# A change to a kernel

A Trainium2 kernel in Tile for eight cores. Each change is traced through the code before it is run; then its result is given, and at the end why.

## The inputs

From the reference program:

~~~python
kernel_name = 'mk_prb_d1_jaxref_r4_85c1eb'
~~~

The reference program's inputs, by name, type and shape, before any split over the cores:

~~~text
L0_attn_x: bfloat16 [4, 512, 512]
L0_attn_w_in: bfloat16 [512, 2320]
L0_attn_conv_w: bfloat16 [1280, 4]
L0_attn_conv_b: bfloat16 [1280]
L0_attn_dt_bias: bfloat16 [16]
L0_attn_A_log: bfloat16 [16]
L0_attn_D: bfloat16 [16]
L0_attn_norm_w: bfloat16 [1024]
L0_attn_w_out: bfloat16 [1024, 512]
L0_ffn_W1: bfloat16 [2048, 512]
L0_ffn_W2: bfloat16 [512, 2048]
L0_ffn_W3: bfloat16 [2048, 512]
~~~

## The kernel

This version passes the check below.

~~~python
import numpy as np
import ml_dtypes
import concourse.bass as bass
from concourse import mybir
from concourse.replica_groups import PhysicalAddress, get_dma_mask_from_physical, logical_to_physical_core_id
ACT = mybir.ActivationFunctionType
ALU = mybir.AluOpType
BF = mybir.dt.bfloat16
F32 = mybir.dt.float32
GROUPS = [list(range(8))]
ALL = ("core_a", "core_b", "hbm")
def input_shard_spec():
    return {
        "L0_attn_x": (("core_a", "core_b"), "hbm", None),
        "L0_ffn_W1": (ALL, None),
        "L0_ffn_W2": (ALL, None),
        "L0_ffn_W3": (ALL, None),
    }
def _hadamard(n):
    h = np.array([[1.0]], dtype=np.float32)
    while h.shape[0] < n:
        h = np.block([[h, h], [h, -h]])
    return h.astype(np.float32)
def _route(arm, rank):
    src = logical_to_physical_core_id(arm.logical, 0, trn_type="TRN2")
    dst = logical_to_physical_core_id(arm.logical - arm.logical % 8 + rank, 0, trn_type="TRN2")
    pa = PhysicalAddress.from_phys(dst)
    return dict(pid=pa.pnc, routing_id=pa.rid, dma_engine_mask=get_dma_mask_from_physical(src, dst))
def kernel(tc, ins, outs):
    nc = tc.nc
    x_d = ins["L0_attn_x"]
    w_in = ins["L0_attn_w_in"]
    conv_w = ins["L0_attn_conv_w"]
    conv_b = ins["L0_attn_conv_b"]
    dt_bias = ins["L0_attn_dt_bias"]
    A_log = ins["L0_attn_A_log"]
    D_d = ins["L0_attn_D"]
    norm_w = ins["L0_attn_norm_w"]
    w_out = ins["L0_attn_w_out"]
    W1 = ins["L0_ffn_W1"]
    W2 = ins["L0_ffn_W2"]
    W3 = ins["L0_ffn_W3"]
    out = outs[0]
    ti = np.arange(128)
    had = _hadamard(128)
    tab = np.concatenate([np.eye(128), ti[:, None] <= ti[None, :], ti[:, None] > ti[None, :], had], axis=1)
    tab_d = nc.inline_tensor(tab.astype(ml_dtypes.bfloat16), "fftab")
    from contextlib import ExitStack
    st = ExitStack()
    with st:
        P1 = st.enter_context(tc.sbuf_pool(name="p1", bufs=1))
        W = st.enter_context(tc.sbuf_pool(name="wk", bufs=3))
        SG = st.enter_context(tc.sbuf_pool(name="sg", bufs=6))
        PM = st.enter_context(tc.psum_pool(name="pm", bufs=1))
        PT = st.enter_context(tc.psum_pool(name="pt", bufs=1))
        def sb(shape, dt, name, tag=None):
            return P1.tile(shape, dt, name=name, tag=tag or name)
        turn = {"mm": [1, 2, 3, 4, 5], "tr": [0, 1]}
        def bank(kind):
            turn[kind].append(turn[kind].pop(0))
            return "%s%d" % (kind, turn[kind][-1])
        def mm_tile(tag=None):
            return PM.tile([128, 512], F32, name="mm", tag=tag or bank("mm"))
        def tr_tile():
            return PT.tile([128, 8, 128], BF, name="tr", tag=bank("tr"))
        ENG = mybir.EngineType
        wrm = sb([128, 128], BF, "wrm")
        nc.vector.memset(wrm[:], 0.0)
        xt = sb([128, 2, 512], BF, "xt")
        for c in range(2):
            nc.sync.dma_start(out=xt[:, c, :], in_=x_d[0, c * 128:(c + 1) * 128, :])
        sm = sb([10, 768], BF, "sm")
        nc.scalar.dma_start(out=sm[:, 0:512], in_=conv_w[:, :].rearrange("(b p) k -> b (p k)", p=128))
        ctab = sb([128, 512], BF, "ctab")
        nc.scalar.dma_start(out=ctab[:], in_=tab_d[:, :])
        nc.scalar.preload_act_table_set("natural_log_exp_and_others")
        nc.scalar.dma_start(out=sm[:, 512:640], in_=conv_b[:].rearrange("(b p) -> b p", p=128))
        dtb = sb([1, 16], BF, "dtb")
        nc.gpsimd.dma_start(out=dtb[:], in_=dt_bias[:].unsqueeze(0))
        alog = sb([128, 16], BF, "alog")
        nc.gpsimd.dma_start(out=alog[:], in_=A_log[:].partition_broadcast(128))
        nc.vector.memset(sm[:, 640:768], 0.0)
        nc.gpsimd.dma_start(out=sm[0:8, 640:768], in_=norm_w[:].rearrange("(b p) -> b p", p=128))
        wi = sb([128, 4, 2320], BF, "wi")
        wv = w_in[:, :].rearrange("(k p) e -> p k e", p=128)
        nc.sync.dma_start(out=wi[:, :, 2048:2320], in_=wv[:, :, 2048:2320])
        w1n = sb([128, 2, 512], BF, "w1n")
        nc.sync.dma_start(out=w1n[:], in_=W1[:, :].rearrange("(b p) d -> p b d", p=128))
        w3n = sb([128, 2, 512], BF, "w3n")
        nc.sync.dma_start(out=w3n[:], in_=W3[:, :].rearrange("(b p) d -> p b d", p=128))
        nc.sync.dma_start(out=wi[:, :, 1024:1536], in_=wv[:, :, 1024:1536])
        nc.sync.dma_start(out=wi[:, :, 1536:2048], in_=wv[:, :, 1536:2048])
        w2n = sb([64, 2048], BF, "w2n")
        wo = sb([128, 8, 512], BF, "wo")
        eps = sb([128, 4], F32, "eps")
        nc.vector.memset(eps[:], 1e-5)
        mv = sb([128, 3, 2], F32, "mv")
        nc.vector.memset(mv[:], 1.0)
        xh = sb([4, 512], BF, "xh")
        hf = sb([128, 1], F32, "hf")
        with tc.collective(replica_groups=GROUPS, shared_outs=[xh[:]], sems=1, stream="h") as cc:
            for arm in tc.SwitchCoreId([ENG.Pool], n=128):
                rank = arm.logical % 8
                nc.gpsimd.memset(hf[:], float(rank & 1))
                cc.remote_dma(xh[:], xt[124:128, 1, :], remote_sem=cc.sems[0], **_route(arm, rank ^ 1))
            cc.wait_inc(cc.sems[0], 16, acquire=[xh[:]])
        sh = sb([128, 1024], BF, "sh")
        ev = sb([128, 2, 8, 512], BF, "ev")
        wa = [sb([128, 8, 1024], BF, "wa%d" % i) for i in range(3)]
        def opened(outs, sems, stream):
            cm = tc.collective(replica_groups=GROUPS, shared_outs=[o[:] for o in outs], sems=sems, stream=stream)
            return cm, cm.__enter__()
        cm, cc = opened(wa[0:2], 2, "w")
        idb = ctab[:, 0:128]
        Tb = ctab[:, 128:256]
        Ub = ctab[:, 256:384]
        Hb = ctab[:, 384:512]
        Ob = sb([1, 128], BF, "Ob")
        nc.vector.memset(Ob[:], 1.0)
        Of = sb([128, 128], BF, "Of")
        nc.vector.memset(Of[:], 1.0)
        Dbc = sb([128, 16], BF, "Dbc")
        nc.gpsimd.dma_start(out=Dbc[:], in_=D_d[:].partition_broadcast(128))
        mhalf = sb([128, 4], F32, "mhalf")
        nc.vector.memset(mhalf[:], -0.5)
        def hv(ap):
            return ap.rearrange("p (h e) -> p h e", e=64)
        st.enter_context(tc.manual_schedule(engines={ENG.PE, ENG.Activation, ENG.DVE, ENG.Pool}))
        psm = mm_tile("mm0")
        def warm(n):
            for _ in range(n):
                nc.tensor.matmul(psm[:, 384:512], lhsT=wrm[:], rhs=wrm[:], start=True, stop=True)
        st6 = sb([128, 3, 6], F32, "st6")
        lnv = sb([128, 3], F32, "lnv")
        rstd = sb([128, 3], F32, "rstd")
        xn = sb([128, 2, 512], BF, "xn")
        xnh = sb([4, 512], BF, "xnh")
        def rstd_of(c, n):
            nc.scalar.activation(lnv[0:n, c:c + 1], mv[0:n, c, 1:2], ACT.Ln, bias=eps[0:n, 0:1])
            nc.scalar.activation(rstd[0:n, c:c + 1], lnv[0:n, c:c + 1], ACT.Exp, scale=-0.5)
        for c in range(2):
            nc.vector.bn_stats(st6[:, c, :], xt[:, c, :])
            nc.vector.bn_aggr(mv[:, c, :], st6[:, c, :])
            rstd_of(c, 128)
        warm(30)
        trs = tr_tile()
        tv = trs[:].rearrange("p a b -> p (a b)")
        cwv = sm[:, 0:512].rearrange("b (p k) -> b k p", k=4)
        for k in range(4):
            nc.tensor.transpose(tv[:, k * 10:(k + 1) * 10], cwv[:, k, :], idb[0:10, 0:10])
        cbc = sb([128, 50], F32, "cbc")
        warm(6)
        xnT = sb([128, 4, 260], BF, "xnT")
        trx = []
        for c in range(2):
            nc.vector.tensor_scalar(xn[:, c, :], xt[:, c, :], mv[:, c, 0:1], rstd[:, c:c + 1],
                                    ALU.subtract, ALU.mult)
            if c == 0:
                nc.vector.tensor_copy(cbc[:, 0:40], tv[:, 0:40])
            tr = tr_tile()
            for k in range(4):
                nc.tensor.transpose(tr[:, k, :], xn[:, c, k * 128:(k + 1) * 128], idb)
            warm(2)
            trx.append(tr)
        nc.vector.tensor_copy(xnT[:, :, 4:132], trx[0][:, 0:4, :])
        nc.scalar.copy(xnT[:, :, 132:260], trx[1][:, 0:4, :])
        nc.vector.bn_stats(st6[0:4, 2, :], xh[:])
        nc.vector.bn_aggr(mv[0:4, 2, :], st6[0:4, 2, :])
        A128 = sb([128, 16], F32, "A128")
        nc.scalar.activation(A128[:], alog[:], ACT.Exp)
        rstd_of(2, 4)
        for c in range(2):
            o = psm[:, c * 16:(c + 1) * 16]
            for k in range(4):
                nc.tensor.matmul(o, lhsT=xnT[:, k, 4 + c * 128:132 + c * 128], rhs=wi[:, k, 2304:2320],
                                 start=(k == 0), stop=False)
            nc.tensor.matmul(o, lhsT=Ob[0:1, :], rhs=dtb[0:1, :], start=False, stop=True)
            if c == 0:
                warm(2)
        dtr = sb([128, 32], F32, "dtr")
        nc.vector.tensor_copy(dtr[:], psm[:, 0:32])
        dab = sb([128, 32], F32, "dab")
        nc.scalar.activation(dab[:], dtr[:], ACT.Abs)
        nc.scalar.activation(dab[:], dab[:], ACT.Exp, scale=-1.0)
        nc.scalar.activation(dab[:], dab[:], ACT.Ln, bias=1.0)
        nc.vector.tensor_scalar(xnh[:], xh[:], mv[0:4, 2, 0:1], rstd[0:4, 2:3], ALU.subtract, ALU.mult)
        mine = sb([128, 3, 1024], BF, "mine")
        w1a, w3a, w2a = wa
        w2v = w2a[:].rearrange("p r (j d) -> p r j d", d=64)
        xp = sb([128, 10, 260], BF, "xp")
        def wprep(i):
            src = (w1n, w3n)[i]
            tr = tr_tile()
            for k in range(4):
                for b in range(2):
                    nc.tensor.transpose(tr[:, 2 * k + b, :], src[:, b, k * 128:(k + 1) * 128], idb)
            return tr[:].rearrange("p a b -> p (a b)")
        pj = {}
        def pmain(b):
            pj[b] = mm_tile()
            for k in range(4):
                nc.tensor.matmul(pj[b][:, 4:260], lhsT=wi[:, k, 1024 + b * 128:1152 + b * 128], rhs=xnT[:, k, 4:260],
                                 start=(k == 0), stop=(k == 3))
        def phalo(b):
            for k in range(4):
                nc.tensor.matmul(pj[b][:, 0:4], lhsT=wi[:, k, 1024 + b * 128:1152 + b * 128], rhs=xnT[:, k, 0:4],
                                 start=(k == 0), stop=(k == 3))
        def pevac(b, act):
            (nc.scalar.copy if act else nc.vector.tensor_copy)(xp[:, b, :], pj[b][:, 0:260])
        def proj(b, act=True):
            pj[b] = mm_tile()
            for k in range(4):
                nc.tensor.matmul(pj[b][:, 0:260], lhsT=wi[:, k, 1024 + b * 128:1152 + b * 128], rhs=xnT[:, k, :],
                                 start=(k == 0), stop=(k == 3))
            pevac(b, act)
        t1 = wprep(0)
        nc.scalar.copy(mine[:, 0, :], t1)
        pmain(8)
        trh = PM.tile([128, 8, 128], BF, name="trh", tag=bank("mm"))
        for k in range(4):
            nc.tensor.transpose(trh[:, k, 0:4], xnh[:, k * 128:(k + 1) * 128], idb[0:4, 0:4])
        nc.tensor.transpose(trh[:, 5, 0:10], sm[:, 512:640], idb[0:10, 0:10])
        nc.tensor.transpose(trh[:, 4, 0:10], sm[:, 640:768], idb[0:10, 0:10])
        t3 = wprep(1)
        rr = sb([128, 2, 512], BF, "rr")
        dt = sb([128, 2, 16], F32, "dt")
        dtf = dt[:].rearrange("p c h -> p (c h)")
        nc.vector.scalar_tensor_tensor(dtf, dtr[:], 0.0, dab[:], ALU.max, ALU.add)
        nc.vector.tensor_scalar(xnT[:, :, 0:4], trh[:, 0:4, 0:4], hf[:], None, ALU.mult)
        dtA = sb([128, 2, 16], F32, "dtA")
        nc.vector.scalar_tensor_tensor(dtA[:], dt[:], -1.0,
                                       A128[:].unsqueeze(1).to_broadcast([128, 2, 16]), ALU.mult, ALU.mult)
        dtAf = dtA[:].rearrange("p c h -> p (c h)")
        nw = sb([128, 10], F32, "nw")
        dtAp = sb([128, 32, 2], BF, "dtAp")
        nc.vector.tensor_copy(dtAp[:], dtAf.unsqueeze(2).to_broadcast([128, 32, 2]))
        phalo(8)
        pevac(8, True)
        nc.scalar.copy(mine[:, 1, :], t3)
        proj(9)
        R = sb([128, 2, 16, 128], BF, "R")
        Lm = sb([128, 2, 16, 128], BF, "Lm")
        def mkR(c, h0, n):
            (nc.gpsimd if c else nc.vector).tensor_tensor(
                R[:, c, h0:h0 + n, :].rearrange("p h (e t) -> p h e t", t=2),
                Tb.rearrange("p (e t) -> p e t", t=2).unsqueeze(1).to_broadcast([128, n, 64, 2]),
                dtAp[:, c * 16 + h0:c * 16 + h0 + n, :].unsqueeze(2).to_broadcast([128, n, 64, 2]), ALU.mult)
        mkR(0, 0, 8)
        inc0 = cc.remote_dma_broadcast_einops(wa[0][:], mine[:, 0, :], remote_sem=cc.sems[0], repeat="R p f -> S p R f")
        mkR(1, 0, 8)
        nc.vector.tensor_copy(nw[:], trh[:, 4, 0:10])
        nc.vector.tensor_copy(cbc[:, 40:50], trh[:, 5, 0:10])
        def expL(c, g):
            pm = mm_tile()
            nc.tensor.matmul(pm[:], lhsT=Ub, rhs=R[:, c, 4 * g:4 * g + 4, :].rearrange("p h l -> p (h l)"),
                             start=True, stop=True)
            nc.scalar.activation(Lm[:, c, 4 * g:4 * g + 4, :].rearrange("p h l -> p (h l)"), pm[:], ACT.Exp)
        decp = sb([128, 96, 2], BF, "decp")
        dtp = sb([128, 32, 2], BF, "dtp")
        ddp = sb([128, 32, 2], BF, "ddp")
        cd1 = decp[:, 48:64, :]
        cdp = decp[:, 32:48, :]
        elp = decp[:, 64:96, :]
        xc = sb([128, 10, 256], BF, "xc")
        accb = sb([128, 8, 256], BF, "accb")
        slot = {0: 0, 2: 2, 4: 4, 8: 6}
        def conv_dve(b0):
            T = P1.tile([128, 4, 2, 256], BF, name="T", tag=("t", "tmp")[b0 in (2, 4)])
            for k in range(4):
                for i in range(2):
                    b = b0 + i
                    nc.vector.tensor_scalar(T[:, k, i, :], xp[:, b, 1 + k:257 + k],
                                            cbc[:, k * 10 + b:k * 10 + b + 1],
                                            None if k else cbc[:, 40 + b:41 + b], ALU.mult,
                                            ALU.bypass if k else ALU.add)
            return b0, T
        def conv_sum(b0, T):
            Tf = T[:].rearrange("p k i l -> p (k i l)")
            nc.vector.tensor_tensor(Tf[:, 0:1024], Tf[:, 0:1024], Tf[:, 1024:2048], ALU.add)
            nc.vector.tensor_tensor(accb[:, slot[b0]:slot[b0] + 2, :].rearrange("p i l -> p (i l)"), Tf[:, 0:512],
                                    Tf[:, 512:1024], ALU.add)
        def conv_pool(b):
            acc = P1.tile([128, 256], F32, name="acc%d" % b, tag="acc%d" % b)
            tp = P1.tile([128, 256], F32, name="tapp", tag="tapp")
            for k in range(4):
                cw = cbc[:, k * 10 + b:k * 10 + b + 1].to_broadcast([128, 256])
                nc.gpsimd.tensor_tensor((tp if k else acc)[:], xp[:, b, 1 + k:257 + k], cw, ALU.mult)
                if k:
                    nc.gpsimd.tensor_tensor(acc[:], acc[:], tp[:], ALU.add)
            return acc[:]
        def silu(*blocks):
            for b in blocks:
                nc.scalar.activation(xc[:, b, :], acc[b], ACT.Silu, bias=cbc[:, 40 + b:41 + b])
        acc = {}
        mkR(0, 8, 8)
        proj(0, False)
        expL(0, 0)
        proj(1, False)
        proj(2)
        expL(0, 1)
        nc.vector.tensor_copy(dtp[:], dtf.unsqueeze(2).to_broadcast([128, 32, 2]))
        proj(3)
        expL(0, 2)
        inc1 = cc.remote_dma_broadcast_einops(wa[1][:], mine[:, 1, :], remote_sem=cc.sems[1], repeat="R p f -> S p R f")
        cc.wait_inc(cc.sems[0], inc0, acquire=[wa[0][:]])
        cc.wait_inc(cc.sems[1], inc1, acquire=[wa[1][:]])
        cm.__exit__(None, None, None)
        cm, cc = opened([sh], 1, "s")
        mkR(1, 8, 8)
        conv_sum(*conv_dve(0))
        nc.tensor.matmul(psm[:, 32:64], lhsT=Ub, rhs=dtAp[:, :, 0], start=True, stop=True)
        nc.tensor.matmul(psm[:, 64:96], lhsT=Of[:], rhs=dtAp[:, :, 0], start=True, stop=True)
        nc.tensor.matmul(psm[:, 96:128], lhsT=Tb, rhs=dtAp[:, :, 0], start=True, stop=True)
        nc.scalar.activation(decp[:], psm[:, 32:128].unsqueeze(2).to_broadcast([128, 96, 2]), ACT.Exp)
        turn["mm"].append(0)
        expL(0, 3)
        proj(6)
        acc[6] = conv_pool(6)
        proj(4)
        expL(1, 0)
        nc.scalar.dma_start(out=wi[:, :, 0:1024], in_=wv[:, :, 0:1024])
        nc.scalar.dma_start(out=w2n[:], in_=W2[:, :])
        nc.scalar.dma_start(out=wo[:], in_=w_out[:, :].rearrange("(b p) d -> p b d", p=128))
        proj(5)
        expL(1, 1)
        conv_sum(*conv_dve(2))
        proj(7)
        acc[7] = conv_pool(7)
        expL(1, 2)
        expL(1, 3)
        nc.scalar.preload_act_table_set("silu_and_others")
        conv_sum(*conv_dve(8))
        zs = sb([128, 2, 1024], BF, "zs")
        zp = {}
        def zact(c, j):
            nc.scalar.activation(zs[:, c, j * 512:(j + 1) * 512], zp[c, j][:], ACT.Silu)
        def zproj(c, j, later=False):
            pm = mm_tile()
            for k in range(4):
                nc.tensor.matmul(pm[:], lhsT=xnT[:, k, 4 + c * 128:132 + c * 128],
                                 rhs=wi[:, k, j * 512:(j + 1) * 512], start=(k == 0), stop=(k == 3))
            zp[c, j] = pm
            if not later:
                zact(c, j)
        Xt = sb([128, 2, 1024], BF, "Xt")
        Xd = sb([128, 2, 1024], BF, "Xd")
        Xdd = sb([128, 2, 1024], BF, "Xdd")
        stf = sb([128, 1024], BF, "stf")
        tmp = sb([128, 1024], BF, "tmpb", "w1n")
        stb = sb([128, 1024], BF, "stb", "w3n")
        sout = sb([128, 1024], BF, "sout")
        DX = sb([128, 2, 1024], BF, "DX")
        def skip(j):
            js = slice(j * 512, (j + 1) * 512)
            nc.gpsimd.tensor_tensor(
                DX[:, :, js].rearrange("p c (h e) -> p c h e", e=64),
                Xt[:, :, js].rearrange("p c (h e) -> p c h e", e=64),
                Dbc[:, 8 * j:8 * j + 8].unsqueeze(1).unsqueeze(3).to_broadcast([128, 2, 8, 64]), ALU.mult)
        def xtok(j):
            tr = tr_tile()
            for c in range(2):
                for b in range(4):
                    nc.tensor.transpose(tr[:, 4 * c + b, :], xc[:, 4 * j + b, c * 128:(c + 1) * 128], idb)
            def evac():
                (nc.scalar.copy if j else nc.vector.tensor_copy)(Xt[:, :, j * 512:(j + 1) * 512], tr[:].rearrange("p (c b) e -> p c (b e)", c=2))
            return evac
        def scale_tok(dst, j, f):
            for c in range(2):
                js = slice(j * 512, (j + 1) * 512)
                nc.vector.tensor_tensor(
                    dst[:, c, js].rearrange("p (h e t) -> p h e t", h=8, t=2),
                    Xt[:, c, js].rearrange("p (h e t) -> p h e t", h=8, t=2),
                    f[:, c * 16 + 8 * j:c * 16 + 8 * j + 8, :].unsqueeze(2).to_broadcast([128, 8, 32, 2]), ALU.mult)
        def state(j):
            js = slice(j * 512, (j + 1) * 512)
            pa = mm_tile()
            nc.tensor.matmul(pa[:], lhsT=Btok[:, 0, :], rhs=Xdd[:, 0, js], start=True, stop=True)
            pb = mm_tile()
            nc.tensor.matmul(pb[:], lhsT=Btok[:, 1, :], rhs=Xdd[:, 1, js], start=True, stop=True)
            nc.scalar.copy(stf[:, js], pa[:])
            nc.scalar.copy(stb[:, js], pb[:])
            nc.vector.tensor_tensor(tmp[:, js].rearrange("p (h e t) -> p h e t", h=8, t=2),
                                    stf[:, js].rearrange("p (h e t) -> p h e t", h=8, t=2),
                                    cd1[:, 8 * j:8 * j + 8, :].unsqueeze(2).to_broadcast([128, 8, 32, 2]), ALU.mult)
            nc.vector.tensor_tensor(sout[:, js], tmp[:, js], stb[:, js], ALU.add)
        def silu_dve(b0, n):
            i0 = slot[b0]
            nc.scalar.activation(xc[:, b0:b0 + n, :], accb[:, i0:i0 + n, :], ACT.Silu)
        Btok = sb([128, 2, 128], BF, "Btok")
        Gm = sb([128, 2, 128], BF, "Gm")
        def gram():
            pg = mm_tile()
            for c in range(2):
                nc.tensor.matmul(pg[:, c * 128:(c + 1) * 128], lhsT=xc[:, 8, c * 128:(c + 1) * 128],
                                 rhs=xc[:, 9, c * 128:(c + 1) * 128], start=True, stop=True)
            tr = tr_tile()
            for c in range(2):
                nc.tensor.transpose(tr[:, c, :], xc[:, 8, c * 128:(c + 1) * 128], idb)
            def evac():
                nc.vector.tensor_tensor(Gm[:], pg[:, 0:256].rearrange("p (c l) -> p c l", c=2),
                                        Tb.unsqueeze(1).to_broadcast([128, 2, 128]), ALU.mult)
                nc.vector.tensor_copy(Btok[:], tr[:, 0:2, :])
            return evac
        def mkM(c):
            (nc.vector, nc.gpsimd)[c].tensor_tensor(Lm[:, c, :, :], Lm[:, c, :, :],
                                                    Gm[:, c, :].unsqueeze(1).to_broadcast([128, 16, 128]), ALU.mult)
        hT = sb([128, 16, 256], BF, "hT", "R")
        sgs, ups = {}, {}
        def ffn_mm(r, w):
            pp = mm_tile()
            for i in range(2):
                for k in range(4):
                    nc.tensor.matmul(pp[:, i * 256:(i + 1) * 256],
                                     lhsT=w[:, r, k * 256 + i * 128:k * 256 + i * 128 + 128],
                                     rhs=xnT[:, k, 4:260], start=(k == 0), stop=(k == 3))
            return pp
        def gate(r):
            pp = ffn_mm(r, w1a)
            sgs[r] = SG.tile([128, 512], BF, name="sg", tag="sg")
            nc.scalar.activation(sgs[r][:], pp[:], ACT.Silu)
        def up(r):
            pp = ffn_mm(r, w3a)
            ups[r] = W.tile([128, 512], BF, name="up", tag="up")
            nc.scalar.copy(ups[r][:], pp[:])
        def hmul(r):
            nc.vector.tensor_tensor(hT[:, 2 * r:2 * r + 2, :].rearrange("p a b -> p (a b)"), ups[r][:], sgs[r][:],
                                    ALU.mult)
        S0 = sh
        S1 = sb([128, 1024], BF, "S1")
        y = sb([128, 2, 1024], BF, "y", "w2n")
        t = sb([128, 2, 1024], BF, "t")
        ssq = sb([128, 2], F32, "ssq")
        rs2 = sb([128, 2], F32, "rs2")
        junk = sb([128, 1024], BF, "junk", "ta")
        yT = sb([128, 8, 256], BF, "yT", "Xdd")
        yo = sb([128, 2, 1024], BF, "yo", "tmp")
        yl = sb([128, 2, 1024], BF, "yl", "xp")
        def yoff(c):
            for j in range(2):
                js = slice(j * 512, (j + 1) * 512)
                pm = mm_tile()
                nc.tensor.matmul(pm[:], lhsT=xc[:, 9, c * 128:(c + 1) * 128], rhs=(S0, S1)[c][:, js],
                                 start=True, stop=True)
                nc.scalar.copy(yo[:, c, js], pm[:])
        def yloc(c):
            for j in range(2):
                pm = mm_tile()
                for h in range(8):
                    hh = 8 * j + h
                    nc.tensor.matmul(pm[:, h * 64:(h + 1) * 64], lhsT=Lm[:, c, hh, :],
                                     rhs=Xd[:, c, hh * 64:(hh + 1) * 64], start=True, stop=True)
                nc.scalar.copy(yl[:, c, j * 512:(j + 1) * 512], pm[:])
        def yskip(c):
            nc.gpsimd.tensor_tensor(yl[:, c, :], yl[:, c, :], DX[:, c, :], ALU.add)
        def yadd(c):
            nc.vector.tensor_tensor(t[:, c, :].rearrange("p (h e t) -> p h e t", h=16, t=2),
                                    yo[:, c, :].rearrange("p (h e t) -> p h e t", h=16, t=2),
                                    elp[:, c * 16:c * 16 + 16, :].unsqueeze(2).to_broadcast([128, 16, 32, 2]), ALU.mult)
            nc.vector.tensor_tensor(t[:, c, :], t[:, c, :], yl[:, c, :], ALU.add)
            nc.vector.tensor_tensor(y[:, c, :], t[:, c, :], zs[:, c, :], ALU.mult)
        def ysquare(c):
            nc.scalar.activation(junk[:], y[:, c, :], ACT.Square, accum_out=ssq[:, c:c + 1])
        def rnorm(c):
            nc.vector.scalar_tensor_tensor(ssq[:, c:c + 1], ssq[:, c:c + 1], 1.0 / 1024.0, eps[:, 0:1],
                                           ALU.mult, ALU.add)
            nc.gpsimd.tensor_tensor(rs2[:, c:c + 1], ssq[:, c:c + 1], mhalf[:, 0:1], ALU.pow)
        def yscale(c):
            nc.vector.tensor_scalar(y[:, c, :], y[:, c, :], rs2[:, c:c + 1], None, ALU.mult)
        def ytr(c):
            tr = tr_tile()
            for b in range(8):
                nc.tensor.transpose(tr[:, b, :], y[:, c, b * 128:(b + 1) * 128], idb)
            nc.vector.tensor_tensor(yT[:, :, c * 128:(c + 1) * 128], tr[:],
                                    nw[:, 0:8].unsqueeze(2).to_broadcast([128, 8, 128]), ALU.mult)
        w2t = sb([128, 1024], BF, "w2t")
        ta = sb([128, 1024], BF, "ta")
        tb = sb([128, 1024], BF, "tb")
        def w2tr():
            tr = tr_tile()
            trv = tr[:].rearrange("p a b -> p (a b)")
            for j in range(16):
                nc.tensor.transpose(trv[:, j * 64:(j + 1) * 64], w2n[:, j * 128:(j + 1) * 128], idb[0:64, 0:64])
            nc.scalar.copy(w2t[:], trv)
        def had():
            for g in range(2):
                pm = mm_tile()
                nc.tensor.matmul(pm[:], lhsT=Hb, rhs=w2t[:, g * 512:(g + 1) * 512], start=True, stop=True)
                nc.scalar.activation(ta[:, g * 512:(g + 1) * 512], pm[:], ACT.Copy, scale=float(1.0 / np.sqrt(2048.0)))
        def fly(src, dst, s, eng=nc.vector):
            n = 1024 // (2 * s)
            sv = src.rearrange("p (n t s) -> p n t s", n=n, t=2)
            dv = dst.rearrange("p (n t s) -> p n t s", n=n, t=2)
            eng.tensor_tensor(dv[:, :, 0, :], sv[:, :, 0, :], sv[:, :, 1, :], ALU.add)
            eng.tensor_tensor(dv[:, :, 1, :], sv[:, :, 0, :], sv[:, :, 1, :], ALU.subtract)
        silu_dve(0, 4)
        gate(0)
        silu_dve(8, 2)
        gate(1)
        silu(6)
        gate(2)
        gate(3)
        gate(4)
        conv_sum(*conv_dve(4))
        ex = xtok(0)
        gate(5)
        eg = gram()
        eg()
        nc.vector.tensor_tensor(ddp[:], decp[:, 0:32, :], dtp[:], ALU.mult)
        ex()
        mkM(1)
        scale_tok(Xdd, 0, ddp)
        silu_dve(4, 2)
        silu(7)
        up(0)
        scale_tok(Xd, 0, dtp)
        hmul(0)
        up(1)
        mkM(0)
        xtok(1)()
        skip(0)
        skip(1)
        hmul(1)
        scale_tok(Xdd, 1, ddp)
        up(2)
        w2tr()
        zproj(0, 0)
        scale_tok(Xd, 1, dtp)
        hmul(2)
        state(0)
        state(1)
        for arm in tc.SwitchCoreId([ENG.Pool], n=128):
            cc.remote_dma(sh[:], sout[:], remote_sem=cc.sems[0], **_route(arm, (arm.logical % 8) ^ 1))
        cc.wait_inc(cc.sems[0], 16, acquire=[sh[:]])
        cm.__exit__(None, None, None)
        cm, cc = opened([w2a], 1, "w2")
        had()
        yloc(0)
        fly(ta[:], tb[:], 512)
        fly(tb[:], ta[:], 256)
        up(3)
        fly(ta[:], tb[:], 128)
        fly(tb[:], mine[:, 2, :], 64)
        hmul(3)
        inc = cc.remote_dma_broadcast_einops(w2a[:], mine[:, 2, :], remote_sem=cc.sems[0],
                                             repeat="R p f -> S p R f")
        cc.wait_inc(cc.sems[0], inc, acquire=[w2a[:]])
        cm.__exit__(None, None, None)
        cm, cc = opened([ev], 5, "o")
        yskip(0)
        zproj(0, 1)
        yloc(1)
        yskip(1)
        nc.gpsimd.tensor_tensor(rr[:], xt[:], xn[:], ALU.add)
        up(4)
        hmul(4)
        nc.vector.tensor_scalar(decp[:, 32:96, :].rearrange("p (g c h) t -> p g c h t", g=2, c=2)[:, :, 0, :, :],
                                decp[:, 32:96, :].rearrange("p (g c h) t -> p g c h t", g=2, c=2)[:, :, 0, :, :],
                                hf[:], None, ALU.mult)
        nc.vector.tensor_tensor(S1[:].rearrange("p (h e t) -> p h e t", h=16, t=2),
                                S0[:].rearrange("p (h e t) -> p h e t", h=16, t=2),
                                cdp.unsqueeze(2).to_broadcast([128, 16, 32, 2]), ALU.mult)
        nc.vector.tensor_tensor(S1[:], S1[:], stf[:], ALU.add)
        yoff(0)
        zproj(1, 0)
        up(5)
        hmul(5)
        yadd(0)
        zproj(1, 1)
        yoff(1)
        gate(6)
        ysquare(0)
        up(6)
        yadd(1)
        rnorm(0)
        yscale(0)
        hmul(6)
        gate(7)
        ysquare(1)
        up(7)
        hmul(7)
        oo = sb([128, 2, 512], BF, "oo")
        pieces = ((0, 0, 256), (0, 256, 256), (1, 0, 256), (1, 256, 256))
        accs = {}
        def down(p, at=None, fn=None):
            c, d0, dn = p
            accs[p] = mm_tile()
            for b in range(16):
                if b == at:
                    fn()
                nc.tensor.matmul(accs[p][:, 0:dn], lhsT=hT[:, b, c * 128:(c + 1) * 128],
                                 rhs=w2v[:, d0 // 64:(d0 + dn) // 64, b, :], start=(b == 0), stop=False)
        def proj_out(p):
            c, d0, dn = p
            ds = slice(d0, d0 + dn)
            for b in range(8):
                nc.tensor.matmul(accs[p][:, 0:dn], lhsT=yT[:, b, c * 128:(c + 1) * 128], rhs=wo[:, b, ds],
                                 start=False, stop=(b == 7))
            nc.vector.tensor_tensor(oo[:, c, ds], accs[p][:, 0:dn], rr[:, c, ds], ALU.add)
        def mid0():
            ytr(0)
            rnorm(1)
            yscale(1)
        down(pieces[0], 11, mid0)
        down(pieces[1], 13, lambda: ytr(1))
        for p in pieces[:2]:
            proj_out(p)
        for p in pieces[2:]:
            down(p)
            proj_out(p)
        ov = out[:, :, :].rearrange("b (h c p) d -> p c (b h) d", h=2, c=2, p=128)
        parts = [(p, 1, 8) for p in pieces[:-1]] + [(pieces[-1], 1, 4), (pieces[-1], 4, 8)]
        for arm in tc.SwitchCoreId([ENG.Pool], n=128):
            rank = arm.logical % 8
            base = arm.logical - rank
            if rank == 0:
                cc.wait_entry_barrier(synchronizes=[])
                for i, ((c, d0, dn), r0, r1) in enumerate(parts):
                    n = sum(bin(get_dma_mask_from_physical(
                        logical_to_physical_core_id(base + r, 0, trn_type="TRN2"),
                        logical_to_physical_core_id(base, 0, trn_type="TRN2"))).count("1") for r in range(r0, r1))
                    cc.wait_inc(cc.sems[i], n, acquire=[ev[:, c, r0:r1, d0:d0 + dn]])
            else:
                for i, ((c, d0, dn), r0, r1) in enumerate(parts):
                    if r0 <= rank < r1:
                        cc.remote_dma(ev[:, c, rank, d0:d0 + dn], oo[:, c, d0:d0 + dn], remote_sem=cc.sems[i],
                                      **_route(arm, 0))
        cm.__exit__(None, None, None)
        pid = nc.sync.partition_id()
        with tc.If(pid == 0):
            for c, d0, dn in pieces:
                ds = slice(d0, d0 + dn)
                nc.sync.dma_start(out=ov[:, c, 0, ds], in_=oo[:, c, ds])
                for p, r0, r1 in parts:
                    if p == (c, d0, dn):
                        nc.sync.dma_start(out=ov[:, c, r0:r1, ds], in_=ev[:, c, r0:r1, ds])
~~~

## The check

Each version is built for the chip and then run in the instruction-level simulator with its race detector on. The run must end, and the outputs must be finite and agree with the reference within bounds. A version can fail by a data race, a semaphore race, a deadlock, NaN or inf, wrong values, a read of memory that it has not written, or a refusal by the build. The simulator fills memory that was never written with NaN and refuses most reads of bytes that still belong to an earlier tile. Tile gives a tile its slot at its first write; tiles of one tag take their slots in the order in which the code first writes them, while other ready work may be reordered; a deadlock over slots is found when the kernel is built.

## Change 1, to the kernel above

~~~diff
--- before.py
+++ after.py
@@ -169,6 +169,13 @@
         A128 = sb([128, 16], F32, "A128")
         nc.scalar.activation(A128[:], alog[:], ACT.Exp)
         rstd_of(2, 4)
+        def wprep(i, ks=range(4), tr=None):
+            src = (w1n, w3n)[i]
+            tr = tr or tr_tile()
+            for k in ks:
+                for b in range(2):
+                    nc.tensor.transpose(tr[:, 2 * k + b, :], src[:, b, k * 128:(k + 1) * 128], idb)
+            return tr
         for c in range(2):
             o = psm[:, c * 16:(c + 1) * 16]
             for k in range(4):
@@ -176,7 +183,7 @@
                                  start=(k == 0), stop=False)
             nc.tensor.matmul(o, lhsT=Ob[0:1, :], rhs=dtb[0:1, :], start=False, stop=True)
             if c == 0:
-                warm(2)
+                t1 = wprep(0, range(2))
         dtr = sb([128, 32], F32, "dtr")
         nc.vector.tensor_copy(dtr[:], psm[:, 0:32])
         dab = sb([128, 32], F32, "dab")
@@ -188,13 +195,6 @@
         w1a, w3a, w2a = wa
         w2v = w2a[:].rearrange("p r (j d) -> p r j d", d=64)
         xp = sb([128, 10, 260], BF, "xp")
-        def wprep(i):
-            src = (w1n, w3n)[i]
-            tr = tr_tile()
-            for k in range(4):
-                for b in range(2):
-                    nc.tensor.transpose(tr[:, 2 * k + b, :], src[:, b, k * 128:(k + 1) * 128], idb)
-            return tr[:].rearrange("p a b -> p (a b)")
         pj = {}
         def pmain(b):
             pj[b] = mm_tile()
@@ -213,8 +213,8 @@
                 nc.tensor.matmul(pj[b][:, 0:260], lhsT=wi[:, k, 1024 + b * 128:1152 + b * 128], rhs=xnT[:, k, :],
                                  start=(k == 0), stop=(k == 3))
             pevac(b, act)
-        t1 = wprep(0)
-        nc.scalar.copy(mine[:, 0, :], t1)
+        wprep(0, range(2, 4), t1)
+        nc.scalar.copy(mine[:, 0, :], t1[:].rearrange("p a b -> p (a b)"))
         pmain(8)
         trh = PM.tile([128, 8, 128], BF, name="trh", tag=bank("mm"))
         for k in range(4):
@@ -236,7 +236,7 @@
         nc.vector.tensor_copy(dtAp[:], dtAf.unsqueeze(2).to_broadcast([128, 32, 2]))
         phalo(8)
         pevac(8, True)
-        nc.scalar.copy(mine[:, 1, :], t3)
+        nc.scalar.copy(mine[:, 1, :], t3[:].rearrange("p a b -> p (a b)"))
         proj(9)
         R = sb([128, 2, 16, 128], BF, "R")
         Lm = sb([128, 2, 16, 128], BF, "Lm")
@@ -523,11 +523,12 @@
         scale_tok(Xdd, 1, ddp)
         up(2)
         w2tr()
-        zproj(0, 0)
+        zproj(0, 0, later=True)
         scale_tok(Xd, 1, dtp)
         hmul(2)
         state(0)
         state(1)
+        zact(0, 0)
         for arm in tc.SwitchCoreId([ENG.Pool], n=128):
             cc.remote_dma(sh[:], sout[:], remote_sem=cc.sems[0], **_route(arm, (arm.logical % 8) ^ 1))
         cc.wait_inc(cc.sems[0], 16, acquire=[sh[:]])
@@ -601,9 +602,10 @@
             rnorm(1)
             yscale(1)
         down(pieces[0], 11, mid0)
-        down(pieces[1], 13, lambda: ytr(1))
-        for p in pieces[:2]:
-            proj_out(p)
+        down(pieces[1])
+        proj_out(pieces[0])
+        ytr(1)
+        proj_out(pieces[1])
         for p in pieces[2:]:
             down(p)
             proj_out(p)
~~~

### Trace

1. Hunks in order.
 (a) `wprep` is defined earlier, with `ks` and `tr` parameters, and returns the tile instead of a flattened view.
 (b) In the dt loop, `warm(2)` on psm columns 384:512 becomes `t1 = wprep(0, range(2))`, writing a tile of pool `pt`.
 (c) The old `wprep` is removed.
 (d) `wprep(0, range(2, 4), t1)` completes the tile, and the ScalarE copy into `mine[:, 0, :]` flattens it at the call.
 (e) The `t3` copy flattens likewise.
 (f) `zproj(0, 0)` becomes `later=True`, with `zact(0, 0)` after `state(1)`. This touches one `mm` bank and `zs`.
 (g) `ytr(1)` leaves the inside of `down(pieces[1])` and sits between `proj_out(pieces[0])` and `proj_out(pieces[1])`. It touches `yT`, a `tr` bank and the accumulators.

2. Names in the new `wprep`. It reads `w1n`, `w3n`, `idb` and `tr_tile`. `w1n` and `w3n` are allocated and loaded by `nc.sync.dma_start(out=w1n[:], ...)` far above, `idb = ctab[:, 0:128]` is set before the manual schedule opens, and `tr_tile` is at the top. `mine` is not used inside it. The call in the dt loop therefore finds every name.
 The expression `tr = tr or tr_tile()` asks for the truth of a tile object on the second call. The tile class is not printed. An ordinary object, or one whose length is its first dimension of 128, is true. If it were false, a second tile would be taken. No printed line suggests that.

3. Blocks of `t1`. The first call has k = 0, 1 and b = 0, 1, so the indices 2k+b are 0, 1, 2, 3. The second has k = 2, 3, giving 4, 5, 6, 7. All eight 128-column blocks of `[128, 8, 128]` are written before `nc.scalar.copy(mine[:, 0, :], t1[:].rearrange(...))`. The flattened view is 1024 columns, matching `mine[:, 0, :]`. `t3 = wprep(1)` takes the defaults, fills 0 to 7 and is flattened at its copy. No unwritten PSUM reaches ScalarE.

4. Rotation of `tr`. The list starts [0, 1]. `trs` gets tr0, `trx[0]` tr1, `trx[1]` tr0, `t1` tr1, `t3` tr0, exactly as before, since no other `tr_tile` call lies between the old and new position of `t1`.
 Is tr1 free at the new point? Its earlier tile is `trx[0]`, whose last reader is `nc.vector.tensor_copy(xnT[:, :, 4:132], trx[0][:, 0:4, :])`, written before the dt loop. The c = 0 dt matmuls need that same `xnT` range, so the PE has in substance waited for it already. The slot opens without a cycle.

5. Accumulation in `psm`. Could splitting the transposes around the c = 1 group damage a sum? The c = 0 group ends with `stop=True` before the transposes, and c = 1 starts afterwards. The transposes go to tr1 while psm sits in mm0. The Trainium skill's PSUM page says a first matmul clears bits over its own 2 KiB bank only, and that a 2-byte transpose overwrites and never accumulates. So the second half of `t1`, which clears its bank's bits, leaves the data of blocks 0 to 3 intact.
 The c = 1 start clears mm0's bits but not the finished c = 0 data. The removed `warm(2)` wrote columns 384:512 only. The readers take 0:32 and 32:128, so no consumer loses a producer.

6. Could PE waiting earlier on `w1n` hang? Its DMA is on the sync queue, behind loads that wait on nothing from the PE. ScalarE and DVE work ahead of the dt loop does not need the c = 1 group. The dependency runs one way, and only time is at stake. Later reuse of the slot, `tmp` under tag "w1n", still comes after every read of `w1n`.

7. Late `zact(0, 0)`: is the bank taken back too soon? After `turn["mm"].append(0)` the list has six tags. Let `zproj(0, 0)` hold tag X. `state(0)` calls `mm_tile` twice (X+1, X+2) and `state(1)` twice (X+3, X+4). Then `zact` is written. `had()` takes X+5 for g = 0 and X again for g = 1. So the reuse of X comes after the ScalarE read in program order, with five live positions of six at most.

8. Order on ScalarE there: the copy of `w2t`, the stf/stb copies for j = 0, then for j = 1, then `zact(0, 0)`, then the `had` copies. The PE order is zproj, four state matmuls, had. The state matmuls need banks X+1 to X+4, whose older readers were written before zproj. The stf copies need only state matmuls. The g = 1 `had` matmul needs `zact`, which needs the zproj matmuls and preceding copies. No arrow points back.
 `zp[c, j] = pm` is set before the `later` test, so the deferred call finds its key. `zs[:, 0, 0:512]` is first read in `yadd(0)`, many lines later. The Silu table was preloaded earlier and no other preload intervenes.

9. The send of `sout` follows `zact` in the text, but `SwitchCoreId` is on Pool and `sout` is written by VectorE from `tmp` and `stb`. The moved activation touches neither of them, nor `cc.sems[0]`. The wait of 16 against the peer's send is unchanged.

10. Tail, PE order: 11 matmuls of down 0, eight transposes of `ytr(0)`, five matmuls, 16 of down 1, eight of proj_out 0, eight transposes of `ytr(1)`, eight of proj_out 1, then pieces 2 and 3.
 Which half of `yT` does each read? `pieces[0]` and `pieces[1]` both have c = 0, reading columns 0:128 from `ytr(0)`. `pieces[2]` is the first with c = 1, reading 128:256, and `ytr(1)` is now before it.

11. VectorE order: the `ytr(0)` product, the first half of `rnorm(1)`, `yscale(1)`, the `oo` add of piece 0, the `ytr(1)` product, the `oo` add of piece 1. The piece 0 add waits for proj_out 0, which needs only the `ytr(0)` product. The `ytr(1)` transposes need `yscale(1)`, earlier on VectorE, whose `rs2` comes from Pool. Even if tracking of `yT` were coarse, proj_out 1 would wait for the `ytr(1)` product, which waits for transposes already ahead on the PE. There is no circle.

12. Open sums during `ytr(1)`: piece 0 is closed and piece 1 is still open in its own `mm` bank, while the transposes write a `tr` bank. The clearing of bits stays off the open sum. `accs` tags and the alternation of tr tags keep the former sequence, and `down` with `at=None` never calls `fn`.

13. Weighing. Every hunk moves work to a place where its producers come earlier and its consumers later. The riskiest new access is the delayed ScalarE read of the zproj bank. It is closed by `turn["mm"].append(0)`, since six tags cover the four taken by `state`. What remains is the unprinted truth value of a tile in `tr or tr_tile()`. The forecast is that the version should pass.

Verdict before the run: it passes the check (chance of passing: 93 in 100).

### Result

The version passed the check.

## Why change 1 passed

A near version deadlocked:

~~~text
concourse.bass_interp.DeadlockException: Deadlock detected!
Tile mm_1084 (needed by I-1085, InstMatmult from kernel.py::487) is waiting for a slot of tag 'mm2' of pool 'pm' (bufs=1); all of that tag's slots are held by mm_924.
If the tiles on a line above must be live at the same time, raise bufs= for their tag or give some of them another tag.
Core 0, ins I-1086, InstActivation from kernel.py::488 deadlocked waiting for instruction I-1085, InstMatmult from kernel.py::487 to complete in instruction I-1086
Core 0, ins I-1087, InstActivation from kernel.py::336 deadlocked waiting for instruction I-1086, InstActivation from kernel.py::488 to start in instruction I-1087
[cut]
~~~

From that version to this one:

~~~diff
--- before.py
+++ after.py
@@ -529,4 +529,5 @@
         state(0)
         state(1)
+        zact(0, 0)
         for arm in tc.SwitchCoreId([ENG.Pool], n=128):
             cc.remote_dma(sh[:], sout[:], remote_sem=cc.sems[0], **_route(arm, (arm.logical % 8) ^ 1))
@@ -535,5 +536,4 @@
         cm, cc = opened([w2a], 1, "w2")
         had()
-        zact(0, 0)
         yloc(0)
         fly(ta[:], tb[:], 512)
~~~

The easiest place to break was the delayed ScalarE read of the `zproj(0, 0)` bank. `zproj(0, 0, later=True)` leaves its tile unread. `state(0)` and `state(1)` then take four more tags through `mm_tile()`, and `had()` takes two. After `turn["mm"].append(0)` the ring has six tags, so `had` with g = 0 takes the sixth and g = 1 comes back to the first, which zproj holds. With `bufs=1`, that tag is free only when `zact(0, 0)` has read it.

This version writes `zact(0, 0)` right after `state(1)`, before `had()`, so the read precedes the reuse on ScalarE.

The near version wrote it after `had()`. Its message shows the circle: `mm_1084` waits for tag 'mm2', held by `mm_924`, the zproj tile: counting the `bank("mm")` calls in the printed order gives mm2 to `zproj(0, 0)` and again to `had` with g = 1. Activation I-1086 waits for matmul I-1085, and activation I-1087 waits for I-1086 to start. By that count and the code's order, I-1085 and I-1086 are the g = 1 matmul and copy of `had`, and I-1087 is `zact`. The only reader that could free the bank stood behind the copy that needed it.

The deciding rule, one slot per tag freed by its last reader, comes from `bufs=1` and the message; the fixed order comes from `tc.manual_schedule`.

The trace in hindsight. The forecast was right. Step 7 decided it: it counted X, four `state` tiles, then X+5 and X again in `had()`, and step 8 gave the matching ScalarE order; the near version's deadlock confirms that count.

Steps 1 to 12 hold. Step 13 credits the wrong line: `turn["mm"].append(0)` is in the near version too, which deadlocked, and five tags would also have covered zproj and the four `state` tiles; what closes the access is that `zact(0, 0)` is written before `had()`.

Step 2 rested on a guess about the truth value of a tile in `tr = tr or tr_tile()`. The pass settles it: a false value would have put blocks 4 to 7 in another tile and left half of the copied one unwritten by this call. The pass also settles the open doubts about the earlier `t1` and the later `ytr(1)` for the simulator; a run on the chip is not run.

To carry over. When the read of a PSUM tile is postponed in a manually scheduled kernel, count the `mm_tile()` calls from its allocation to its reader: once the ring of single-slot tags has returned to that tile's tag, the read must not stand, in its engine's fixed order, behind work that needs the new tile.
